# Decode pipeline retiming: index loads split between two issuing engines, prologue reordered, output bias added by accumulating DMA

A Trainium2 kernel in raw Bass for eight cores, reviewed for correctness before it was run.

## The reference

~~~python
import numpy as np
import jax
import jax.numpy as jnp
def _softmax(x, axis=-1):
    return jax.nn.softmax(x, axis=axis)
def _gelu(x):
    return jax.nn.gelu(x, approximate=True)
def _silu(x):
    return jax.nn.silu(x)
def _sigmoid(x):
    return jax.nn.sigmoid(x)
def _layernorm(x, axis=-1, eps=1e-5):
    m = jnp.mean(x, axis=axis, keepdims=True)
    v = jnp.var(x, axis=axis, keepdims=True)
    return (x - m) / jnp.sqrt(v + eps)
def _scatter_add(tgt, idx, src, axis=0):
    return tgt.at[idx].add(src)
def _segment_sum(src, seg, n):
    return jax.ops.segment_sum(src, seg, n)
kernel_name = 'mk_prb_d1_jaxref_2048_a8fe0f'
def setup_inputs(seed: int = 0):
    np.random.seed(seed)
    _w = jnp.asarray
    def _L0_attn_setup():
        import jax, jax.numpy as jnp
        import numpy as np
        D_MODEL = 2048
        N_HEADS = 16
        D_K = D_MODEL // N_HEADS
        EPS = 1e-06
        key = jax.random.key(seed)
        ks = jax.random.split(key, 9)
        s = 1.0 / np.sqrt(D_MODEL)
        return {'x': jax.random.normal(ks[0], (4, 4096, D_MODEL), dtype=jnp.float32), 'Wq': jax.random.normal(ks[1], (D_MODEL, D_MODEL), dtype=jnp.float32) * s, 'bq': jnp.zeros((D_MODEL,), dtype=jnp.float32), 'Wk': jax.random.normal(ks[2], (D_MODEL, D_MODEL), dtype=jnp.float32) * s, 'bk': jnp.zeros((D_MODEL,), dtype=jnp.float32), 'Wv': jax.random.normal(ks[3], (D_MODEL, D_MODEL), dtype=jnp.float32) * s, 'bv': jnp.zeros((D_MODEL,), dtype=jnp.float32), 'Wo': jax.random.normal(ks[4], (D_MODEL, D_MODEL), dtype=jnp.float32) * s, 'bo': jnp.zeros((D_MODEL,), dtype=jnp.float32)}
    _L0_attn_in = _L0_attn_setup()
    def _L0_ffn_setup():
        import jax, jax.numpy as jnp
        import numpy as np
        HIDDEN = 2048
        INTER = 5504
        LUT_SIZE = 16
        def _ghost_linear(x, idx, lut):
            w = lut[idx]
            return jnp.einsum('bsh,oh->bso', x, w)
        key = jax.random.key(seed)
        k_x, k_lut, k_g, k_u, k_d = jax.random.split(key, 5)
        x = jax.random.normal(k_x, (2, 4096, HIDDEN), dtype=jnp.float32)
        lut = jax.random.normal(k_lut, (LUT_SIZE,), dtype=jnp.float32) * 0.02
        gate_idx = jax.random.randint(k_g, (INTER, HIDDEN), 0, LUT_SIZE, dtype=jnp.int32)
        up_idx = jax.random.randint(k_u, (INTER, HIDDEN), 0, LUT_SIZE, dtype=jnp.int32)
        down_idx = jax.random.randint(k_d, (HIDDEN, INTER), 0, LUT_SIZE, dtype=jnp.int32)
        return {'x': x, 'lut': lut, 'gate_idx': gate_idx, 'up_idx': up_idx, 'down_idx': down_idx}
    _L0_ffn_in = _L0_ffn_setup()
    _d = {
        "L0_attn_x": _L0_attn_in["x"],
        "L0_attn_Wq": _L0_attn_in["Wq"],
        "L0_attn_bq": _L0_attn_in["bq"],
        "L0_attn_Wk": _L0_attn_in["Wk"],
        "L0_attn_bk": _L0_attn_in["bk"],
        "L0_attn_Wv": _L0_attn_in["Wv"],
        "L0_attn_bv": _L0_attn_in["bv"],
        "L0_attn_Wo": _L0_attn_in["Wo"],
        "L0_attn_bo": _L0_attn_in["bo"],
        "L0_ffn_lut": _L0_ffn_in["lut"],
        "L0_ffn_gate_idx": _L0_ffn_in["gate_idx"],
        "L0_ffn_up_idx": _L0_ffn_in["up_idx"],
        "L0_ffn_down_idx": _L0_ffn_in["down_idx"],
    }
    _x0 = _d["L0_attn_x"]
    _d["L0_attn_x"] = jax.random.normal(jax.random.fold_in(jax.random.key(seed), 1), (2, 4096, 2048), dtype=_x0.dtype)
    del _x0
    return _d
def reference(L0_attn_x, L0_attn_Wq, L0_attn_bq, L0_attn_Wk, L0_attn_bk, L0_attn_Wv, L0_attn_bv, L0_attn_Wo, L0_attn_bo, L0_ffn_lut, L0_ffn_gate_idx, L0_ffn_up_idx, L0_ffn_down_idx):
    def _L0_attn_ref(x, Wq, bq, Wk, bk, Wv, bv, Wo, bo):
        import jax, jax.numpy as jnp
        import numpy as np
        D_MODEL = 2048
        N_HEADS = 16
        D_K = D_MODEL // N_HEADS
        EPS = 1e-06
        b, n, _ = x.shape
        h, d = (N_HEADS, D_K)
        def proj(W, bias):
            y = jnp.einsum('bnm,dm->bnd', x, W) + bias
            return y.reshape(b, n, h, d).transpose(0, 2, 1, 3)
        Q = jax.nn.relu(proj(Wq, bq))
        K = jax.nn.relu(proj(Wk, bk))
        V = proj(Wv, bv)
        pos = jnp.arange(n, dtype=x.dtype)
        decay = jnp.exp(-pos / n)[None, None, :, None]
        Q = Q * decay
        K = K * decay
        KV = jnp.einsum('bhnd,bhne->bhde', K, V)
        Ksum = K.sum(axis=2)
        Z = 1.0 / (jnp.einsum('bhnd,bhd->bhn', Q, Ksum)[..., None] + EPS)
        out = jnp.einsum('bhnd,bhde->bhne', Q, KV) * Z
        out = out.transpose(0, 2, 1, 3).reshape(b, n, h * d)
        return jnp.einsum('bnm,dm->bnd', out, Wo) + bo
    def _L0_ffn_ref(x, lut, gate_idx, up_idx, down_idx):
        import jax, jax.numpy as jnp
        import numpy as np
        HIDDEN = 2048
        INTER = 5504
        LUT_SIZE = 16
        def _ghost_linear(x, idx, lut):
            w = lut[idx]
            return jnp.einsum('bsh,oh->bso', x, w)
        gate = _ghost_linear(x, gate_idx, lut)
        up = _ghost_linear(x, up_idx, lut)
        h = jax.nn.silu(gate) * up
        return _ghost_linear(h, down_idx, lut)
    x = L0_attn_x
    xn = _layernorm(x, axis=-1)
    x = x + _L0_attn_ref(xn, L0_attn_Wq, L0_attn_bq, L0_attn_Wk, L0_attn_bk, L0_attn_Wv, L0_attn_bv, L0_attn_Wo, L0_attn_bo) + _L0_ffn_ref(xn, L0_ffn_lut, L0_ffn_gate_idx, L0_ffn_up_idx, L0_ffn_down_idx)
    return x
~~~

## The kernel before

This version passed the check below.

Parts that the change does not touch are left out, as marked.

~~~python
import contextlib
import numpy as np
import ml_dtypes
import concourse.bass as bass
import concourse.mybir as mybir
from concourse.bass_utils import run_bass_kernel_spmd
F32 = mybir.dt.float32
BF16 = mybir.dt.bfloat16
I8 = mybir.dt.int8
I32 = mybir.dt.int32
U16 = mybir.dt.uint16
U8 = mybir.dt.uint8
AF = mybir.ActivationFunctionType
ALU = mybir.AluOpType
D = 2048
H = 16
S = 4096
T = 1024
NT = 32
OT = 8
DC = 16
IC = 43
NG = 2 * IC
NK = 3 * IC
NU = 4 * NT
NS = 3
WCH = 16
NW3 = 6
LN_EPS = 1e-5
Z_EPS = 1e-6
# ... lines 31 to 34 left out
def first_unit(t):
    return t if t < OT else 32 + 4 * (t - OT)
def vec_pairs(k):
    if k < 32:
        return 0 if k % 4 == 0 else 1
# ... lines 40 to 44 left out
def act_planes(k):
    return 8 - vec_pairs(k)
def ring_no(k, i):
    return 7 * k + (i - 1, i, i if i < VEC2 else i + 1)[vec_pairs(k)]
def min_needs(k, m):
    return PL0[k] + (m + 2, m + 1, m + 1 if m < VEC2 else m)[vec_pairs(k)]
VEC2 = 5
PL0 = [0]
for _k in range(NK):
    PL0.append(PL0[-1] + act_planes(_k))
PL_ALL = PL0[NK]
def planes_by_unit():
    out, n = [], PL_PRO
    for u in range(NU):
        if u >= 4:
            n += 2 if u < 6 else (4 if u % (5 if u < 72 else 8) == 0 else 3)
        out.append(n)
    return out
PL_PRO = 8
PL_A = planes_by_unit()
PL_Q = [PL_A[-1] + 25 * (g + 1) // 16 for g in range(2 * H)]
KS = 0
while PL0[KS + 2] <= PL_Q[-1]:
    KS += 2
PL_G = [PL_Q[-1] + 6 * (ic + 1) for ic in range(IC)]
PL_D = [PL_G[-1] + 36 + 44 * q for q in range(4)]
NCH = WCH + IC
NEV = NCH - 8 - (WCH - 1) + 1
def tile_at(planes):
    return max(k for k in range(NK + 1) if PL0[k] <= planes)
PRE_K = [tile_at(PL_G[-1]) + d for d in (2, 8, 15, 22)]
GRP = [(0, 3), (3, 3), (6, 3), (9, 3), (12, 2), (14, 2)]
def build():
    nc = bass.Bass("TRN2", target_bir_lowering=False, dynamic_dma_scratch_size=4096)
    xb = nc.dram_tensor("xb", [S, D], F32, kind="ExternalInput").ap()
    wk = nc.dram_tensor("wk", [4, 128, DC * 512], F32, kind="ExternalInput").ap()
    wv = nc.dram_tensor("wv", [4, 128, DC * 512], F32, kind="ExternalInput").ap()
    wq = nc.dram_tensor("wq", [4, 128, DC * 512], F32, kind="ExternalInput").ap()
    wo = nc.dram_tensor("wo", [4, 128, WCH * 512], F32, kind="ExternalInput").ap()
    bk = nc.dram_tensor("bk", [128, D], F32, kind="ExternalInput").ap()
    bv = nc.dram_tensor("bv", [128, D], F32, kind="ExternalInput").ap()
    bq = nc.dram_tensor("bq", [128, H], F32, kind="ExternalInput").ap()
    bo = nc.dram_tensor("bo", [128, D], F32, kind="ExternalInput").ap()
    gidx = nc.dram_tensor("gidx", [NK, 128, 2 * D], I8, kind="ExternalInput").ap()
    lut16 = nc.dram_tensor("lut16", [1, 16], F32, kind="ExternalInput").ap()
    dkc = nc.dram_tensor("dkc", [128, NT], F32, kind="ExternalInput").ap()
    epc = nc.dram_tensor("epc", [128, OT], F32, kind="ExternalInput").ap()
    eye_in = nc.dram_tensor("eye_in", [128, 128], BF16, kind="ExternalInput").ap()
    y = nc.dram_tensor("y", [T, D], F32, kind="ExternalOutput").ap()
    wh = nc.dram_tensor("wh", [NK, 128, D], BF16, kind="Internal").ap()
    es = contextlib.ExitStack()
    with es:
        def sb(stack, name, shape, dt):
            return stack.enter_context(nc.sbuf_tensor(name, shape, dt))
        def ps(name, shape, dt):
            return es.enter_context(nc.psum_tensor(name, shape, dt))
        def sem(name):
            return es.enter_context(nc.semaphore(name))
# ... lines 103 to 121 left out
        ksum = sb(es, "ksum", [128, H], F32)
        epc_sb = sb(es, "epc_sb", [128, OT], F32)
        zz = sb(es, "zz", [128, 4], F32)
        hi = sb(es, "hi", [128, 8], F32)
# ... lines 126 to 132 left out
        w3r = [sb(es, f"w3r{i}", [128, D], BF16) for i in range(NW3)]
        xoB = [sb(es, f"xo{i}", [128, 512], F32) for i in (4, 5, 6, 7)]
        gi = [sb(es, f"gi{i}", [128, 2 * D], I8) for i in range(2)]
        pln = [sb(es, f"pln{i}", [128, D], U16) for i in range(NS)]
        wdec = [sb(es, f"wdec{i}", [128, D], U16) for i in range(2)]
# ... lines 138 to 154 left out
        esS.close()
        xts = [xt0] + xt12 + [xt3]
        xns = [xn0] + xn12
        esQ = contextlib.ExitStack()
        wq_bf = sb(esQ, "wq_bf", [128, 4, DC, 512], BF16)
        QT = sb(esQ, "QT", [128, H, T], BF16)
        OTs = sb(esQ, "OTs", [128, H, T], BF16)
# ... lines 162 to 165 left out
        esQ.close()
        esF = contextlib.ExitStack()
        hT = sb(esF, "hT", [128, IC, T], BF16)
        wo_s0 = sb(esF, "wo_s0", [128, 8, 512], BF16)
        sb(esF, "pad_f", [128, 1024], BF16)
        sb(esF, "pad_f0", [128, H, T], BF16)
        wring = [sb(esF, f"wring{i}", [128, D], BF16) for i in range(3)]
        sb(esF, "pad_f1", [128, 2048], BF16)
        wo_s1 = sb(esF, "wo_s1", [128, 8, 512], BF16)
        sb(esF, "pad_f2", [128, 16], BF16)
        silu = [sb(esF, f"silu{i}", [128, 512], F32) for i in range(2)]
        bo_q = sb(esF, "bo_q", [128, 512], F32)
        esF.close()
        esD = contextlib.ExitStack()
        sb(esD, "pad_d0", [128, IC + 5, T], BF16)
        sb(esD, "pad_d1", [128, H, T], BF16)
        wo_s2 = sb(esD, "wo_s2", [128, 8, 512], BF16)
        xo = [sb(esD, f"xo{i}", [128, 512], F32) for i in range(4)] + xoB
        esD.close()
        wos = [wo_s0, wo_s1, wo_s2]
        kvb = [ps(f"kvb{i}", [128, 512], F32) for i in range(5)]
        pp = [ps(f"pp{i}", [128, 512], F32) for i in range(2)]
        with nc.psum_tensor("ps_t", [128, 8, 128], BF16) as ps_t:
# ... lines 189 to 199 left out
        s_eye = sem("s_eye")
        s_dk = sem("s_dk")
        s_bq = sem("s_bq")
        s_bk0 = sem("s_bk0")
        s_bk = sem("s_bk")
        s_bv = sem("s_bv")
# ... lines 206 to 209 left out
        s_sc8 = sem("s_sc8")
        s_x = [sem(f"s_x{i}") for i in range(4)]
        s_wk0 = [sem(f"s_wk0{i}") for i in range(4)]
        s_wv0 = [sem(f"s_wv0{i}") for i in range(4)]
        s_wk = [sem(f"s_wk{i}") for i in range(4)]
        s_wv = [sem(f"s_wv{i}") for i in range(4)]
        s_wq = [sem(f"s_wq{i}") for i in range(4)]
        s_var = sem("s_var")
        s_sq = sem("s_sq")
# ... lines 219 to 223 left out
        s_xe = sem("s_xe")
        s_k = sem("s_k")
        s_v = sem("s_v")
        s_kv = sem("s_kv")
        s_ke = sem("s_ke")
        s_ve = sem("s_ve")
        s_gis = [sem(f"s_gis{i}") for i in range(2)]
        s_gi = [sem(f"s_gi{i}") for i in range(2)]
        s_whs = [sem(f"s_whs{i}") for i in range(2)]
        s_e = sem("s_e")
# ... lines 234 to 246 left out
        s_si = sem("s_si")
        s_h = sem("s_h")
        s_wos = [sem(f"s_wos{i}") for i in range(3)]
        s_w3 = [sem(f"s_w3{i}") for i in range(NW3)]
        s_ch = sem("s_ch")
        s_d = sem("s_d")
        s_bo = sem("s_bo")
        s_xo = [sem(f"s_xo{i}") for i in range(8)]
        s_pre = sem("s_pre")
        s_ye = sem("s_ye")
        s_y = [sem(f"s_y{i}") for i in range(8)]
        def x_slot(t):
            return t % 4 if t < OT else 0
        def x_round(t):
            return t // 4 + 1 if t < OT else 3 + (t - OT)
        def xn_slot(t):
            return t % 3 if t < OT else 0
        def xT(t, dc):
            if t < OT:
                return xown[:, dc, t * 128 : (t + 1) * 128]
            return xmid[t % 2][:, dc, :]
        def xT_half(t, g):
            return xown[:, g * 8 : (g + 1) * 8, t * 128 : (t + 1) * 128]
        def dec_idx(eng, k):
            if k >= 2:
                eng.wait_ge(s_pl, PL0[k - 1])
                if vec_pairs(k - 2):
                    eng.wait_ge(s_mn, 7 * (k - 2) + (1, 1, VEC2 + 1)[vec_pairs(k - 2)])
            eng.dma_start(out=gi[k % 2][:], in_=gidx[k, :, :]).then_inc((s_gis if k < KS + 2 else s_gi)[k % 2], 16)
        def dec_out(eng, k):
            eng.wait_ge(s_mn, 7 * (k + 1))
            eng.dma_start(out=wh[k, :, :], in_=wdec[k % 2][:].bitcast(BF16)).then_inc((s_whs if k < KS else s_wh)[k % 2], 16)
        def wh_done(eng, k):
            if k < KS:
                eng.wait_ge(s_whs[k % 2], 16 * (k // 2 + 1))
            else:
                eng.wait_ge(s_wh[k % 2], 16 * ((k - KS) // 2 + 1))
        act_at = [0, 0]
        def dec_act(scalar, upto):
            while PL0[act_at[0]] + act_at[1] < min(upto, PL_ALL):
                k, i = act_at
                if i == 0:
                    scalar.wait_ge(s_e, k + 1)
                if i == 0 and vec_pairs(k) == 0:
                    if k >= 2:
                        wh_done(scalar, k - 2)
                    out = wdec[k % 2]
                else:
# ... lines 295 to 297 left out
                    out = pln[n % NS]
                p = i if vec_pairs(k) else (i + 7) % 8
                scalar.activation(out[:], gi[k % 2][:].bitcast(BF16), AF.Abs, bias=bi8[:, p : p + 1],
                                  scale=sc8[:, p : p + 1]).then_inc(s_pl, 1)
                act_at[1] += 1
                if act_at[1] == act_planes(k):
                    act_at[0], act_at[1] = k + 1, 0
        def dec_code(vector, k):
            w32 = gi[k % 2][:].bitcast(I32)
            if k < KS + 2:
                vector.wait_ge(s_gis[k % 2], 16 * (k // 2 + 1))
            else:
                vector.wait_ge(s_gi[k % 2], 16 * ((k - KS) // 2))
            vector.tensor_scalar(w32, w32, 0x0E010E01, 0x30003000, ALU.bitwise_and,
                                 ALU.bitwise_or).then_inc(s_e, 1)
        def dec_pair(vector, k, i, w):
            vector.drain()
            vector.tensor_scalar(w[:].bitcast(I32), gi[k % 2][:].bitcast(I32), swi[:, i : i + 1], None,
                                 ALU.bitwise_xor)
            vector.drain()
            vector.tensor_scalar(w[:], w[:], hi[:, i : i + 1], lo[:, i : i + 1], ALU.mult, ALU.max)
        dve_at = [0]
        def dec_dve(vector, upto):
            while dve_at[0] < 7 * NK:
                k, m = divmod(dve_at[0], 7)
                need = min_needs(k, m)
                if need > upto:
                    return
                if m == 2 and k + 1 < NK:
                    dec_code(vector, k + 1)
                if m == 4 and k + 1 < NK and vec_pairs(k + 1):
                    if k >= 1:
                        wh_done(vector, k - 1)
                    dec_pair(vector, k + 1, 7, wdec[(k + 1) % 2])
                if m == VEC2 and vec_pairs(k) == 2:
                    dec_pair(vector, k, 6, pln[(7 * k + m) % NS])
                else:
                    vector.wait_ge(s_pl, need)
                if m > 0 or vec_pairs(k):
                    vector.drain()
                vector.tensor_tensor(wdec[k % 2][:], wdec[k % 2][:], pln[(7 * k + m) % NS][:],
                                     ALU.min).then_inc(s_mn, 1)
                dve_at[0] += 1
        def ln_root(scalar, t):
            scalar.wait_ge(s_var, t + 1)
            scalar.activation(sdev[:], mv[:, 1:2], AF.Sqrt, bias=lneps[:, 0:1]).then_inc(s_sq, 1)
        def ln_stats(vector, t):
            x_t = xts[x_slot(t)]
            vector.wait_ge(s_x[x_slot(t)], 16 * x_round(t))
            for c in range(4):
                vector.bn_stats(st6[:, c, :], x_t[:, c * 512 : (c + 1) * 512])
            vector.drain()
            vector.bn_aggr(mv[:], st6[:])
            vector.drain().then_inc(s_var, 1)
        def ln_scale(vector, t):
            vector.wait_ge(s_sq, t + 1)
            if t >= 2:
# ... lines 355 to 360 left out
        def ln_norm_act(scalar, t):
            x_t, xn = xts[x_slot(t)], xns[xn_slot(t)]
            scalar.wait_ge(s_rs, t + 1)
            if t >= 3:
# ... lines 365 to 370 left out
        def own_evict_a(scalar, t):
            scalar.wait_ge(s_t, 2 * t + 1)
            scalar.copy(xT_half(t, 0), ps_t[:]).then_inc(s_xa, 1)
        def own_evict_b(eng, t):
            eng.wait_ge(s_t, 2 * t + 2)
            if t < 4:
                i = eng.copy(xT_half(t, 1), ps_u)
            else:
                i = eng.tensor_copy(xT_half(t, 1), ps_u)
            i.then_inc(s_xb, 1)
        def own_pe(tensor, t):
# ... lines 382 to 391 left out
        def ln_norm(vector, t):
# ... lines 393 to 396 left out
            if t > OT:
                vector.wait_ge(s_xe, 16 * (t - OT))
            for g in range(2):
                vector.tensor_scalar(xn[:, g * 1024 : (g + 1) * 1024],
# ... lines 401 to 403 left out
        def xT_dma(sync, p):
# ... lines 405 to 407 left out
            sync.dma_start_transpose(xmid[p % 2][:], xns[xn_slot(p)][:]).then_inc(s_xe, 16)
        def k_mm(tensor, u, nxt=None):
            t, j = unit(u)
            if u < 8:
# ... lines 412 to 417 left out
            if t >= OT and j == 0:
                tensor.wait_ge(s_xe, 16 * (t - OT + 1))
            if t == 0 and j > 0:
                tensor.wait_ge(s_wk[j], 64)
            kb = kbank[u % 3] if u < 8 else kpair[u % 2]
            for dc in range(DC):
                if u == 0 and dc % 4 == 0:
                    tensor.wait_ge(s_wk0[dc // 4], 16)
                if nxt is not None and dc == 8:
                    own_pe(tensor, nxt)
                i = tensor.matmul(kb[:], xT(t, dc), wk_bf[:, j, dc, :],
                                  start=(dc == 0), stop=(dc == DC - 1))
            i.then_inc(s_k, 1)
        def v_mm(tensor, u, nxt=None):
            t, j = unit(u)
            if t == 0 and j > 0:
# ... lines 434 to 443 left out
            i.then_inc(s_v, 1)
        def k_evict(vector, u):
            t, j = unit(u)
            kb = kbank[u % 3] if u < 8 else kpair[u % 2]
            vector.wait_ge(s_k, u + 1)
            vector.tensor_tensor(ktmp[:], kb[:], bk_bf[:, j * 512 : (j + 1) * 512], ALU.add)
            vector.drain()
            if u >= 2:
                vector.wait_ge(s_kv, u - 1)
            vector.tensor_scalar(kbuf[u % 2][:], ktmp[:], 0.0, dk_sb[:, t : t + 1],
                                 ALU.max, ALU.mult).then_inc(s_ke, 1)
        def v_evict(scalar, u):
            scalar.wait_ge(s_v, u + 1)
            if u >= 2:
# ... lines 458 to 482 left out
        def kv_evict_last(vector):
            vector.scalar_tensor_tensor(KV_sb[:, 15, 0:125], bv_sb[:, 1920:2045], ksum[:, 15:16],
                                        kvb[0][:, 387:512], ALU.mult, ALU.add)
            vector.scalar_tensor_tensor(KV_sb[:, 15, 125:128], bv_sb[:, 2045:2048], ksum[:, 15:16],
                                        kvb[1][:, 387:390], ALU.mult, ALU.add)
            vector.tensor_copy(KV_sb[:, :, 128], ksum[:])
        def o_mm(tensor, t, g):
# ... lines 490 to 499 left out
        def o_norm(vector, t, g):
            h0, n = GRP[g]
            po = obank[g % 2][:, 0 : 129 * n].rearrange("p (a b) -> p a b", a=n)
            vector.wait_ge(s_z, 6 * t + g + 1)
            if t == 0 and g == 0:
                vector.wait_ge(s_ep, 16)
            vector.tensor_scalar(zz[:, 0:n], po[:, :, 128], epc_sb[:, t : t + 1], None, ALU.add)
            vector.drain()
            vector.reciprocal(zz[:, 0:n], zz[:, 0:n])
            vector.drain()
            if g == 0 and t > 0:
                vector.wait_ge(s_ot, 2 * t)
            vector.tensor_tensor(aO[:, h0 * 128 : (h0 + n) * 128].rearrange("p (a b) -> p a b", a=n),
# ... lines 513 to 524 left out
        def wo_free(n):
            return NEV * (n // 2) + 1 + n % 2
        def w3_wait(eng, n):
            q, ic = divmod(4 * n + 3, IC)
            if ic < IC - 8:
                eng.wait_ge(s_ch, NEV * q + ic + 3)
            else:
                eng.wait_ge(s_d, 8 * (q + 1))
        with nc.Block() as blk:
            @blk.sync
            def _(sync):
                sync.dma_start(out=lut_s[:], in_=lut16).then_inc(s_lut, 16)
                sync.dma_start(out=xts[0][:], in_=xb[0:128, :]).then_inc(s_x[0], 16)
                sync.dma_start(out=eye_sb[:], in_=eye_in).then_inc(s_eye, 16)
                sync.dma_start(out=dk_sb[:], in_=dkc).then_inc(s_dk, 16)
                dec_idx(sync, 0)
                for t in range(1, 4):
                    sync.dma_start(out=xts[t][:], in_=xb[t * 128 : (t + 1) * 128, :]).then_inc(s_x[t], 16)
                dec_idx(sync, 1)
                sync.dma_start(out=bq_sb[:], in_=bq).then_inc(s_bq, 16)
                sync.dma_start(out=epc_sb[:], in_=epc).then_inc(s_ep, 16)
                for t in range(4, OT + 1):
                    sync.wait_ge(s_xn, 2 * (t - 3))
                    sync.dma_start(out=xts[x_slot(t)][:],
                                   in_=xb[t * 128 : (t + 1) * 128, :]).then_inc(s_x[x_slot(t)], 16)
                kd = 0
                for u in range(4, NU):
                    p, r = OT + (u - 28) // 4, (u - 28) % 4
                    if u >= 28 and r == 1 and p < NT:
                        xT_dma(sync, p)
                        if p + 1 < NT:
                            sync.dma_start(out=xts[0][:],
                                           in_=xb[(p + 1) * 128 : (p + 2) * 128, :]).then_inc(s_x[0], 16)
                    while PL0[kd + 1] <= PL_A[u]:
                        dec_idx(sync, kd + 2)
                        dec_out(sync, kd)
                        kd += 1
                sync.wait_ge(s_xn, 2 * NT)
                sync.dma_start(out=bv_sb[:], in_=bv).then_inc(s_bv, 16)
                while kd < KS:
                    dec_idx(sync, kd + 2)
                    dec_out(sync, kd)
                    kd += 1
                for k in range(NG):
                    ic, m = divmod(k, 2)
                    wh_done(sync, k)
                    if k == 0:
# ... lines 572 to 578 left out
                    sync.dma_start(out=wring[k % 3][:], in_=wh[k, :, :]).then_inc(s_wr[k % 3], 16)
                n3 = 0
                for q in range(4):
                    if q == 0:
                        sync.wait_ge(s_u, NG)
                        sync.wait_ge(s_h, NG)
                    else:
                        sync.wait_ge(s_pre, 8 * q)
                    sync.dma_start(out=bo_q[:], in_=bo[:, q * 512 : (q + 1) * 512]).then_inc(s_bo, 16)
                    for t in range(8):
                        if q > 0:
                            sync.wait_ge(s_y[t], 16 * q)
                        sync.dma_start(out=xo[t][:],
                                       in_=xb[t * 128 : (t + 1) * 128,
                                              q * 512 : (q + 1) * 512]).then_inc(s_xo[t], 16)
                    last = IC if q == 3 else NW3 + (q * IC + IC - 8 - 4) // 4
                    while n3 < last:
                        if n3 >= NW3:
                            w3_wait(sync, n3 - NW3)
# ... lines 598 to 602 left out
                    for t in range(8):
                        sync.wait_ge(s_ye, 8 * q + t + 1)
                        sync.dma_start(out=y[t * 128 : (t + 1) * 128, q * 512 : (q + 1) * 512],
                                       in_=xo[t][:]).then_inc(s_y[t], 16)
                for t in range(8):
                    sync.wait_ge(s_y[t], 16 * 4)
            @blk.gpsimd
            def _(gpsimd):
                gpsimd.memset(ones_r[:], 1.0)
                gpsimd.memset(lneps[:], LN_EPS)
                for i in range(8):
                    gpsimd.memset(ebase[:, i : i + 1], float(2.0 ** (38 - 4 * i)))
                for i in range(2):
                    gpsimd.memset(vbuf[i][:, :, 128:129], 1.0)
                gpsimd.drain().then_inc(s_cst, 1)
                for c in range(4):
                    gpsimd.dma_start(out=wk_bf[:, 0, 4 * c : 4 * c + 4, :],
                                     in_=wk[0, :, c * 2048 : (c + 1) * 2048]).then_inc(s_wk0[c], 16)
                gpsimd.dma_start(out=bk_bf[:, 0:512], in_=bk[:, 0:512]).then_inc(s_bk0, 16)
                gpsimd.wait_ge(s_x[2], 16)
                for c in range(4):
                    gpsimd.dma_start(out=wv_bf[:, 0, 4 * c : 4 * c + 4, :],
                                     in_=wv[0, :, c * 2048 : (c + 1) * 2048]).then_inc(s_wv0[c], 16)
                for j in range(1, 4):
                    if j == 1:
                        gpsimd.wait_ge(s_x[1], 32)
                    elif j == 3:
                        gpsimd.wait_ge(s_xn, 2 * OT)
                    for c in range(4):
                        gpsimd.dma_start(out=wk_bf[:, j, 4 * c : 4 * c + 4, :],
                                         in_=wk[j, :, c * 2048 : (c + 1) * 2048]).then_inc(s_wk[j], 16)
                    if j == 1:
                        gpsimd.dma_start(out=bk_bf[:, 512:2048], in_=bk[:, 512:2048]).then_inc(s_bk, 16)
                    elif j == 3:
                        gpsimd.wait_ge(s_t, 2 * OT)
                    for c in range(4):
                        gpsimd.dma_start(out=wv_bf[:, j, 4 * c : 4 * c + 4, :],
                                         in_=wv[j, :, c * 2048 : (c + 1) * 2048]).then_inc(s_wv[j], 16)
                for j in range(4):
                    gpsimd.wait_ge(s_k, 125 + j)
                    for c in range(4):
                        gpsimd.dma_start(out=wq_bf[:, j, 4 * c : 4 * c + 4, :],
                                         in_=wq[j, :, c * 2048 : (c + 1) * 2048]).then_inc(s_wq[j], 16)
                for k in range(KS, NK):
                    if k + 2 < NK:
                        dec_idx(gpsimd, k + 2)
                    dec_out(gpsimd, k)
                    if k == tile_at(PL_G[36]):
                        for i in range(2):
                            gpsimd.wait_ge(s_oT, 2 * OT)
                            gpsimd.dma_start(out=wos[i][:], in_=wo[0, :, i * 4096 : (i + 1) * 4096]).then_inc(s_wos[i], 16)
                    for q in range(4):
                        if k == PRE_K[q]:
                            if q < 3:
                                for i in range(2):
                                    s = 2 * (q + 1) + i
                                    if s == 2:
                                        gpsimd.wait_ge(s_u, NG)
                                    else:
                                        gpsimd.wait_ge(s_ch, wo_free(s - 3))
                                    gpsimd.dma_start(out=wos[s % 3][:],
                                                     in_=wo[q + 1, :, i * 4096 : (i + 1) * 4096]).then_inc(s_wos[s % 3], 16)
                            gpsimd.wait_ge(s_bo, 16 * (q + 1))
                            for t in range(8):
                                gpsimd.wait_ge(s_xo[t], 16 * (q + 1))
                                gpsimd.tensor_tensor(xo[t][:], xo[t][:], bo_q[:],
                                                     ALU.add).then_inc(s_pre, 1)
            @blk.scalar
            def _(scalar):
                scalar.wait_ge(s_lut, 16)
                scalar.copy(lut_b[:], lut_s[:]).then_inc(s_lb, 1)
                scalar.wait_ge(s_cst, 1)
                for t in range(4):
                    ln_root(scalar, t)
                    ln_norm_act(scalar, t)
                    if t > 0:
                        scalar.wait_ge(s_sc8, 1)
                        dec_act(scalar, t + 1)
                    own_evict_a(scalar, t)
                    own_evict_b(scalar, t)
                ln_root(scalar, 4)
                ln_norm_act(scalar, 4)
                dec_act(scalar, 6)
                v_evict(scalar, 0)
                own_evict_a(scalar, 4)
                ln_root(scalar, 5)
                dec_act(scalar, 7)
                v_evict(scalar, 1)
                ln_norm_act(scalar, 5)
                v_evict(scalar, 2)
                dec_act(scalar, 8)
                ln_root(scalar, 6)
                own_evict_a(scalar, 5)
                v_evict(scalar, 3)
                ln_norm_act(scalar, 6)
                for u in range(4, NU):
                    if u in (4, 5):
                        own_evict_a(scalar, u + 2)
                    if u == 4:
                        ln_root(scalar, 7)
                        ln_norm_act(scalar, 7)
                    if u > 28 and u % 4 == 1 and u < NU - 4:
                        dec_act(scalar, PL_A[u - 1] + 1)
                        ln_root(scalar, OT + (u - 28) // 4)
                    dec_act(scalar, PL_A[u])
                    v_evict(scalar, u)
                dec_act(scalar, PL_Q[-1])
                for ic in range(IC):
                    for h2 in range(2):
                        dec_act(scalar, PL_G[ic] - (4, 2)[h2])
                        scalar.wait_ge(s_g, 2 * ic + h2 + 1)
                        if ic > 0:
                            scalar.wait_ge(s_h, 2 * ic + h2 - 1)
                        scalar.activation(silu[h2][:], bank[(4 * ic + h2) % 6][:],
                                          AF.Silu).then_inc(s_si, 1)
                    dec_act(scalar, PL_G[ic])
                dec_act(scalar, PL_ALL)
            @blk.vector
            def _(vector):
# ... lines 722 to 725 left out
                vector.drain()
                vector.tensor_scalar(patm[:], patf[:], 2048.0, None, ALU.is_lt)
                vector.drain()
                vector.scalar_tensor_tensor(patd[:], patf[:], 32768.0, patm[:], ALU.subtract, ALU.mult)
# ... lines 730 to 732 left out
                pr = patf[:].rearrange("p (a b) -> p a b", b=2)
                vector.tensor_tensor(sc8[:], pr[:, :, 0], pr[:, :, 1], ALU.add)
                vector.drain()
                vector.wait_ge(s_cst, 1)
# ... lines 737 to 745 left out
                vector.scalar_tensor_tensor(swt[:], swi[:], 16, swi[:], ALU.logical_shift_left, ALU.bitwise_or)
                vector.drain()
                for i in (6, 7):
                    vector.tensor_scalar(swi[:, i : i + 1], swt[:, i : i + 1],
                                         0x30003000 + i * 0x02000200, None, ALU.bitwise_or)
                vector.drain().then_inc(s_sc8, 1)
                dec_code(vector, 0)
                for t in range(4):
                    ln_stats(vector, t)
                    ln_scale(vector, t)
                    if t > 0:
                        dec_dve(vector, t + 1)
                    if t == 2:
                        vector.wait_ge(s_bk0, 16)
                        vector.wait_ge(s_dk, 16)
                    if t >= 2:
                        k_evict(vector, t - 2)
                ln_stats(vector, 4)
                ln_scale(vector, 4)
                dec_dve(vector, 6)
                own_evict_b(vector, 4)
                ln_stats(vector, 5)
                ln_scale(vector, 5)
                dec_dve(vector, 7)
                k_evict(vector, 2)
                ln_stats(vector, 6)
                k_evict(vector, 3)
                ln_scale(vector, 6)
                dec_dve(vector, 8)
                own_evict_b(vector, 5)
                for u in range(4, NU):
                    if u == 8:
                        vector.wait_ge(s_bk, 16)
                    p, r = OT + (u - 28) // 4, (u - 28) % 4
                    if u == 4:
                        ln_stats(vector, 7)
                    if u in (4, 5):
                        own_evict_b(vector, u + 2)
                    if u == 4:
                        ln_scale(vector, 7)
                    k_evict(vector, u)
                    if u not in (4, 5):
                        dec_dve(vector, PL_A[u - 1] + 1)
                        if u >= 28 and p < NT:
                            if r == 0:
                                ln_stats(vector, p)
                            elif r == 1:
                                ln_norm(vector, p)
                    dec_dve(vector, PL_A[u])
                vector.wait_ge(s_bq, 16)
                for g in range(2 * H):
                    h, h2 = divmod(g, 2)
                    vector.wait_ge(s_q, g + 1)
                    vector.tensor_scalar(QT[:, h, h2 * 512 : (h2 + 1) * 512], qbank[g % 3][:],
                                         bq_sb[:, h : h + 1], 0.0, ALU.add, ALU.max).then_inc(s_qe, 1)
                    if g == 0:
                        vector.wait_ge(s_kv, NU)
                        for b in range(5):
                            vector.tensor_copy(
# ... lines 805 to 811 left out
                    elif g == 16:
                        kv_evict_last(vector)
                        vector.drain().then_inc(s_kvs, 1)
                    dec_dve(vector, PL_Q[g])
                for ic in range(IC):
                    t, s = divmod(ic - 2, 4)
                    for h2 in range(2):
                        dec_dve(vector, PL_G[ic] - (3, 1)[h2])
                        vector.wait_ge(s_si, 2 * ic + h2 + 1)
                        vector.wait_ge(s_u, 2 * ic + h2 + 1)
                        vector.tensor_tensor(hT[:, ic, h2 * 512 : (h2 + 1) * 512], silu[h2][:],
                                             bank[(4 * ic + 2 + h2) % 6][:], ALU.mult).then_inc(s_h, 1)
                        if 0 <= t < OT:
                            if s < 3:
                                o_norm(vector, t, 2 * s + h2)
                            else:
                                oT_evict(vector, t, h2)
                for q in range(4):
                    dec_dve(vector, PL_D[q] if q < 3 else PL_ALL)
                    for t in range(8):
                        vector.wait_ge(s_d, 8 * q + t + 1)
                        vector.wait_ge(s_pre, 8 * q + t + 1)
                        vector.tensor_tensor(xo[t][:], dbank[t][:], xo[t][:], ALU.add).then_inc(s_ye, 1)
                        if t % 2:
                            dec_dve(vector, min(PL_D[q] + t, PL_ALL))
            @blk.tensor
            def _(tensor):
                tensor.wait_ge(s_lb, 1)
# ... lines 840 to 844 left out
                for t in range(3):
                    k_mm(tensor, t, t + 1)
                k_mm(tensor, 3)
                v_mm(tensor, 0, 4)
                v_mm(tensor, 1)
                kv_mm(tensor, 0)
                v_mm(tensor, 2)
                kv_mm(tensor, 1)
                v_mm(tensor, 3, 5)
                kv_mm(tensor, 2)
                for u in range(4, NU):
                    k_mm(tensor, u, u + 2 if u < 6 else None)
                    v_mm(tensor, u)
                    kv_mm(tensor, u - 1)
                tensor.wait_ge(s_ke, NU - 1)
                for h in range(H):
                    j, c0 = h // 4, (h % 4) * 128
                    if h % 4 == 0:
                        tensor.wait_ge(s_wq[j], 64)
                    for h2 in range(2):
                        g = 2 * h + h2
                        if g == 1:
                            tensor.wait_ge(s_ke, NU)
                        elif g >= 3:
                            tensor.wait_ge(s_qe, g - 2)
                        for dc in range(DC):
                            i = tensor.matmul(qbank[g % 3][:], wq_bf[:, j, dc, c0 : c0 + 128],
                                              xown[:, dc, h2 * 512 : (h2 + 1) * 512],
                                              start=(dc == 0), stop=(dc == DC - 1))
                        i.then_inc(s_q, 1)
                        if g == 0:
                            kv_mm(tensor, NU - 1)
                tensor.wait_ge(s_kvs, 1)
                for ic in range(IC):
                    for m in range(2):
                        k = 2 * ic + m
                        tensor.wait_ge(s_wr[k % 3], 16 * (k // 3 + 1))
                        for h2 in range(2):
# ... lines 883 to 893 left out
                            t, s = divmod(ic - 2, 4)
                            if m == 1 and 0 <= t < OT:
                                if s < 3:
                                    o_mm(tensor, t, 2 * s + h2)
# ... lines 898 to 900 left out
                for q in range(4):
# ... lines 902 to 917 left out
                    for t in range(8):
                        if q == 0:
                            if t == 0:
                                tensor.wait_ge(s_oT, 2 * OT)
                            if t in (0, 1, 6, 7):
                                tensor.wait_ge(s_h, NG - 3 + (0, 1, 0, 0, 0, 0, 2, 3)[t])
# ... lines 924 to 940 left out
_NC_CACHE = [None]
# ... lines 942 to 993 left out
~~~

## The change

The change smooths the weight-decode pipeline around the attention prologue. Vector-built planes and index coding move to other steps, fewer planes are decoded before unit 4, and the transposes of own tiles 6 and 7 move into the V matmuls. Index loads from tile 10 on are issued by gpsimd, so they no longer queue behind sync's stores. The output bias is added into the `xo` tiles by accumulating DMAs instead of gpsimd adds, which removes the `bo_q` buffer and its semaphore.

~~~diff
--- before.py
+++ after.py
@@ -47,9 +47,9 @@
 def ring_no(k, i):
     return 7 * k + (i - 1, i, i if i < VEC2 else i + 1)[vec_pairs(k)]
 def min_needs(k, m):
     return PL0[k] + (m + 2, m + 1, m + 1 if m < VEC2 else m)[vec_pairs(k)]
-VEC2 = 5
+VEC2 = 2
 PL0 = [0]
 for _k in range(NK):
     PL0.append(PL0[-1] + act_planes(_k))
 PL_ALL = PL0[NK]
@@ -59,9 +59,10 @@
         if u >= 4:
             n += 2 if u < 6 else (4 if u % (5 if u < 72 else 8) == 0 else 3)
         out.append(n)
     return out
-PL_PRO = 8
+PL_PRO = 6
+KW = 8
 PL_A = planes_by_unit()
 PL_Q = [PL_A[-1] + 25 * (g + 1) // 16 for g in range(2 * H)]
 KS = 0
 while PL0[KS + 2] <= PL_Q[-1]:
@@ -71,9 +72,9 @@
 NCH = WCH + IC
 NEV = NCH - 8 - (WCH - 1) + 1
 def tile_at(planes):
     return max(k for k in range(NK + 1) if PL0[k] <= planes)
-PRE_K = [tile_at(PL_G[-1]) + d for d in (2, 8, 15, 22)]
+PRE_K = [tile_at(PL_G[-1]) + d for d in (2, 10, 17, 24)]
 GRP = [(0, 3), (3, 3), (6, 3), (9, 3), (12, 2), (14, 2)]
 def build():
     nc = bass.Bass("TRN2", target_bir_lowering=False, dynamic_dma_scratch_size=4096)
     xb = nc.dram_tensor("xb", [S, D], F32, kind="ExternalInput").ap()
@@ -173,9 +174,8 @@
         sb(esF, "pad_f1", [128, 2048], BF16)
         wo_s1 = sb(esF, "wo_s1", [128, 8, 512], BF16)
         sb(esF, "pad_f2", [128, 16], BF16)
         silu = [sb(esF, f"silu{i}", [128, 512], F32) for i in range(2)]
-        bo_q = sb(esF, "bo_q", [128, 512], F32)
         esF.close()
         esD = contextlib.ExitStack()
         sb(esD, "pad_d0", [128, IC + 5, T], BF16)
         sb(esD, "pad_d1", [128, H, T], BF16)
@@ -249,11 +249,10 @@
         s_wos = [sem(f"s_wos{i}") for i in range(3)]
         s_w3 = [sem(f"s_w3{i}") for i in range(NW3)]
         s_ch = sem("s_ch")
         s_d = sem("s_d")
-        s_bo = sem("s_bo")
         s_xo = [sem(f"s_xo{i}") for i in range(8)]
-        s_pre = sem("s_pre")
+        s_pre = [sem(f"s_pre{i}") for i in range(8)]
         s_ye = sem("s_ye")
         s_y = [sem(f"s_y{i}") for i in range(8)]
         def x_slot(t):
             return t % 4 if t < OT else 0
@@ -271,9 +270,9 @@
             if k >= 2:
                 eng.wait_ge(s_pl, PL0[k - 1])
                 if vec_pairs(k - 2):
                     eng.wait_ge(s_mn, 7 * (k - 2) + (1, 1, VEC2 + 1)[vec_pairs(k - 2)])
-            eng.dma_start(out=gi[k % 2][:], in_=gidx[k, :, :]).then_inc((s_gis if k < KS + 2 else s_gi)[k % 2], 16)
+            eng.dma_start(out=gi[k % 2][:], in_=gidx[k, :, :]).then_inc((s_gis if k < KW + 2 else s_gi)[k % 2], 16)
         def dec_out(eng, k):
             eng.wait_ge(s_mn, 7 * (k + 1))
             eng.dma_start(out=wh[k, :, :], in_=wdec[k % 2][:].bitcast(BF16)).then_inc((s_whs if k < KS else s_wh)[k % 2], 16)
         def wh_done(eng, k):
@@ -303,12 +302,12 @@
                 if act_at[1] == act_planes(k):
                     act_at[0], act_at[1] = k + 1, 0
         def dec_code(vector, k):
             w32 = gi[k % 2][:].bitcast(I32)
-            if k < KS + 2:
+            if k < KW + 2:
                 vector.wait_ge(s_gis[k % 2], 16 * (k // 2 + 1))
             else:
-                vector.wait_ge(s_gi[k % 2], 16 * ((k - KS) // 2))
+                vector.wait_ge(s_gi[k % 2], 16 * ((k - KW) // 2))
             vector.tensor_scalar(w32, w32, 0x0E010E01, 0x30003000, ALU.bitwise_and,
                                  ALU.bitwise_or).then_inc(s_e, 1)
         def dec_pair(vector, k, i, w):
             vector.drain()
@@ -322,11 +321,11 @@
                 k, m = divmod(dve_at[0], 7)
                 need = min_needs(k, m)
                 if need > upto:
                     return
-                if m == 2 and k + 1 < NK:
+                if m == 4 and k + 1 < NK:
                     dec_code(vector, k + 1)
-                if m == 4 and k + 1 < NK and vec_pairs(k + 1):
+                if m == 6 and k + 1 < NK and vec_pairs(k + 1):
                     if k >= 1:
                         wh_done(vector, k - 1)
                     dec_pair(vector, k + 1, 7, wdec[(k + 1) % 2])
                 if m == VEC2 and vec_pairs(k) == 2:
@@ -536,10 +535,12 @@
                 sync.dma_start(out=lut_s[:], in_=lut16).then_inc(s_lut, 16)
                 sync.dma_start(out=xts[0][:], in_=xb[0:128, :]).then_inc(s_x[0], 16)
                 sync.dma_start(out=eye_sb[:], in_=eye_in).then_inc(s_eye, 16)
                 sync.dma_start(out=dk_sb[:], in_=dkc).then_inc(s_dk, 16)
+                sync.dma_start(out=xts[1][:], in_=xb[128:256, :]).then_inc(s_x[1], 16)
                 dec_idx(sync, 0)
-                for t in range(1, 4):
+                for t in (2, 3):
+                    sync.wait_ge(s_wk0[2 * t - 3], 16)
                     sync.dma_start(out=xts[t][:], in_=xb[t * 128 : (t + 1) * 128, :]).then_inc(s_x[t], 16)
                 dec_idx(sync, 1)
                 sync.dma_start(out=bq_sb[:], in_=bq).then_inc(s_bq, 16)
                 sync.dma_start(out=epc_sb[:], in_=epc).then_inc(s_ep, 16)
@@ -555,15 +556,15 @@
                         if p + 1 < NT:
                             sync.dma_start(out=xts[0][:],
                                            in_=xb[(p + 1) * 128 : (p + 2) * 128, :]).then_inc(s_x[0], 16)
                     while PL0[kd + 1] <= PL_A[u]:
-                        dec_idx(sync, kd + 2)
+                        if kd < KW:
+                            dec_idx(sync, kd + 2)
                         dec_out(sync, kd)
                         kd += 1
                 sync.wait_ge(s_xn, 2 * NT)
                 sync.dma_start(out=bv_sb[:], in_=bv).then_inc(s_bv, 16)
                 while kd < KS:
-                    dec_idx(sync, kd + 2)
                     dec_out(sync, kd)
                     kd += 1
                 for k in range(NG):
                     ic, m = divmod(k, 2)
@@ -581,11 +582,8 @@
                 for q in range(4):
                     if q == 0:
                         sync.wait_ge(s_u, NG)
                         sync.wait_ge(s_h, NG)
-                    else:
-                        sync.wait_ge(s_pre, 8 * q)
-                    sync.dma_start(out=bo_q[:], in_=bo[:, q * 512 : (q + 1) * 512]).then_inc(s_bo, 16)
                     for t in range(8):
                         if q > 0:
                             sync.wait_ge(s_y[t], 16 * q)
                         sync.dma_start(out=xo[t][:],
@@ -637,13 +635,22 @@
                         gpsimd.wait_ge(s_t, 2 * OT)
                     for c in range(4):
                         gpsimd.dma_start(out=wv_bf[:, j, 4 * c : 4 * c + 4, :],
                                          in_=wv[j, :, c * 2048 : (c + 1) * 2048]).then_inc(s_wv[j], 16)
-                for j in range(4):
-                    gpsimd.wait_ge(s_k, 125 + j)
-                    for c in range(4):
-                        gpsimd.dma_start(out=wq_bf[:, j, 4 * c : 4 * c + 4, :],
-                                         in_=wq[j, :, c * 2048 : (c + 1) * 2048]).then_inc(s_wq[j], 16)
+                kd = KW
+                for u in range(8, NU):
+                    if u >= 124:
+                        j = u - 124
+                        gpsimd.wait_ge(s_k, u + 1)
+                        for c in range(4):
+                            gpsimd.dma_start(out=wq_bf[:, j, 4 * c : 4 * c + 4, :],
+                                             in_=wq[j, :, c * 2048 : (c + 1) * 2048]).then_inc(s_wq[j], 16)
+                    while kd < KS and PL0[kd + 1] <= PL_A[u]:
+                        dec_idx(gpsimd, kd + 2)
+                        kd += 1
+                while kd < KS:
+                    dec_idx(gpsimd, kd + 2)
+                    kd += 1
                 for k in range(KS, NK):
                     if k + 2 < NK:
                         dec_idx(gpsimd, k + 2)
                     dec_out(gpsimd, k)
@@ -661,52 +668,51 @@
                                     else:
                                         gpsimd.wait_ge(s_ch, wo_free(s - 3))
                                     gpsimd.dma_start(out=wos[s % 3][:],
                                                      in_=wo[q + 1, :, i * 4096 : (i + 1) * 4096]).then_inc(s_wos[s % 3], 16)
-                            gpsimd.wait_ge(s_bo, 16 * (q + 1))
                             for t in range(8):
                                 gpsimd.wait_ge(s_xo[t], 16 * (q + 1))
-                                gpsimd.tensor_tensor(xo[t][:], xo[t][:], bo_q[:],
-                                                     ALU.add).then_inc(s_pre, 1)
+                                gpsimd.dma_start(out=xo[t][:], in_=bo[:, q * 512 : (q + 1) * 512],
+                                                 accum_op=ALU.add).then_inc(s_pre[t], 16)
             @blk.scalar
             def _(scalar):
                 scalar.wait_ge(s_lut, 16)
                 scalar.copy(lut_b[:], lut_s[:]).then_inc(s_lb, 1)
                 scalar.wait_ge(s_cst, 1)
                 for t in range(4):
                     ln_root(scalar, t)
                     ln_norm_act(scalar, t)
-                    if t > 0:
+                    if t >= 2:
                         scalar.wait_ge(s_sc8, 1)
-                        dec_act(scalar, t + 1)
+                        dec_act(scalar, t)
                     own_evict_a(scalar, t)
                     own_evict_b(scalar, t)
                 ln_root(scalar, 4)
                 ln_norm_act(scalar, 4)
-                dec_act(scalar, 6)
+                dec_act(scalar, 4)
                 v_evict(scalar, 0)
                 own_evict_a(scalar, 4)
+                dec_act(scalar, 5)
+                v_evict(scalar, 1)
                 ln_root(scalar, 5)
-                dec_act(scalar, 7)
-                v_evict(scalar, 1)
                 ln_norm_act(scalar, 5)
                 v_evict(scalar, 2)
-                dec_act(scalar, 8)
-                ln_root(scalar, 6)
+                dec_act(scalar, 6)
                 own_evict_a(scalar, 5)
                 v_evict(scalar, 3)
+                ln_root(scalar, 6)
                 ln_norm_act(scalar, 6)
                 for u in range(4, NU):
+                    if u > 28 and u % 4 == 1 and u < NU - 4:
+                        dec_act(scalar, PL_A[u - 1] + 1)
+                        ln_root(scalar, OT + (u - 28) // 4)
+                    dec_act(scalar, PL_A[u])
+                    v_evict(scalar, u)
                     if u in (4, 5):
                         own_evict_a(scalar, u + 2)
                     if u == 4:
                         ln_root(scalar, 7)
                         ln_norm_act(scalar, 7)
-                    if u > 28 and u % 4 == 1 and u < NU - 4:
-                        dec_act(scalar, PL_A[u - 1] + 1)
-                        ln_root(scalar, OT + (u - 28) // 4)
-                    dec_act(scalar, PL_A[u])
-                    v_evict(scalar, u)
                 dec_act(scalar, PL_Q[-1])
                 for ic in range(IC):
                     for h2 in range(2):
                         dec_act(scalar, PL_G[ic] - (4, 2)[h2])
@@ -748,44 +754,48 @@
                 for i in (6, 7):
                     vector.tensor_scalar(swi[:, i : i + 1], swt[:, i : i + 1],
                                          0x30003000 + i * 0x02000200, None, ALU.bitwise_or)
                 vector.drain().then_inc(s_sc8, 1)
+                ln_stats(vector, 0)
+                ln_scale(vector, 0)
+                ln_stats(vector, 1)
+                ln_scale(vector, 1)
                 dec_code(vector, 0)
-                for t in range(4):
-                    ln_stats(vector, t)
-                    ln_scale(vector, t)
-                    if t > 0:
-                        dec_dve(vector, t + 1)
-                    if t == 2:
-                        vector.wait_ge(s_bk0, 16)
-                        vector.wait_ge(s_dk, 16)
-                    if t >= 2:
-                        k_evict(vector, t - 2)
+                ln_stats(vector, 2)
+                ln_scale(vector, 2)
+                vector.wait_ge(s_bk0, 16)
+                vector.wait_ge(s_dk, 16)
+                k_evict(vector, 0)
+                ln_stats(vector, 3)
+                ln_scale(vector, 3)
+                dec_dve(vector, 3)
+                k_evict(vector, 1)
                 ln_stats(vector, 4)
                 ln_scale(vector, 4)
-                dec_dve(vector, 6)
+                dec_dve(vector, 4)
                 own_evict_b(vector, 4)
                 ln_stats(vector, 5)
+                dec_dve(vector, 5)
                 ln_scale(vector, 5)
-                dec_dve(vector, 7)
                 k_evict(vector, 2)
+                k_evict(vector, 3)
                 ln_stats(vector, 6)
-                k_evict(vector, 3)
+                own_evict_b(vector, 5)
                 ln_scale(vector, 6)
-                dec_dve(vector, 8)
-                own_evict_b(vector, 5)
+                dec_dve(vector, 6)
                 for u in range(4, NU):
                     if u == 8:
                         vector.wait_ge(s_bk, 16)
                     p, r = OT + (u - 28) // 4, (u - 28) % 4
-                    if u == 4:
-                        ln_stats(vector, 7)
+                    k_evict(vector, u)
                     if u in (4, 5):
+                        dec_dve(vector, PL_A[u] - 1)
+                        if u == 4:
+                            ln_stats(vector, 7)
                         own_evict_b(vector, u + 2)
-                    if u == 4:
-                        ln_scale(vector, 7)
-                    k_evict(vector, u)
-                    if u not in (4, 5):
+                        if u == 4:
+                            ln_scale(vector, 7)
+                    else:
                         dec_dve(vector, PL_A[u - 1] + 1)
                         if u >= 28 and p < NT:
                             if r == 0:
                                 ln_stats(vector, p)
@@ -829,9 +839,9 @@
                 for q in range(4):
                     dec_dve(vector, PL_D[q] if q < 3 else PL_ALL)
                     for t in range(8):
                         vector.wait_ge(s_d, 8 * q + t + 1)
-                        vector.wait_ge(s_pre, 8 * q + t + 1)
+                        vector.wait_ge(s_pre[t], 16 * (q + 1))
                         vector.tensor_tensor(xo[t][:], dbank[t][:], xo[t][:], ALU.add).then_inc(s_ye, 1)
                         if t % 2:
                             dec_dve(vector, min(PL_D[q] + t, PL_ALL))
             @blk.tensor
@@ -852,10 +862,10 @@
                 kv_mm(tensor, 1)
                 v_mm(tensor, 3, 5)
                 kv_mm(tensor, 2)
                 for u in range(4, NU):
-                    k_mm(tensor, u, u + 2 if u < 6 else None)
-                    v_mm(tensor, u)
+                    k_mm(tensor, u)
+                    v_mm(tensor, u, u + 2 if u < 6 else None)
                     kv_mm(tensor, u - 1)
                 tensor.wait_ge(s_ke, NU - 1)
                 for h in range(H):
                     j, c0 = h // 4, (h % 4) * 128
~~~

## The check

The check is the build for the chip, then a run in the instruction-level simulator with its race detector on. The run must end, and the outputs must be finite and agree with the reference within bounds. The ways it can end:

A. it passes
B. a data race: two accesses to the same memory (SBUF, PSUM or DRAM) that nothing orders, a PSUM bank conflict among them
C. a semaphore race: a wait that different increments can meet, or an increment or clear that is not ordered with a wait and can change what the wait sees
D. deadlock or hang: instructions wait on each other for ever, whether the build finds the cycle, the simulator stops, or the run times out
E. NaN or inf turns up in an output or on the way
F. wrong values: finite, but they differ from the reference by more than the check allows
G. a read of memory that was never written or still holds another tile's data, or an access out of bounds
H. the build refuses the kernel: no space, an operand or instruction that the hardware rules do not allow, or a check of the builder such as low-precision accumulation
I. the chip stops the program with an error

## The review, before the run

**Index loads.** `gi` has two slots.
- Sync issues tiles 0 and 1, then `kd+2` only under `if kd < KW`, which gives 2..9. Gpsimd starts at `kd = KW`, so it issues 10 and up. No tile is skipped or loaded twice.
- Tiles below `KW + 2` increment `s_gis`. Tiles 8 and 9 wait for 80, the fifth increment of each parity. Tiles 10 and 11 wait `s_gi` ≥ 16 and tile 12 waits 32. KW is even, so parity holds.
- Slot reuse is ordered by `wait_ge(s_pl, PL0[k - 1])` and the `s_mn` wait. With VEC2 = 2 that is 7(k-2)+3, after the minimum that follows the plane-6 read.

**Plane ring, NS = 3.** A two-pair tile uses ACT rings 0,1,3,4,5,6, and the vector engine fills ring 2 at `m == VEC2`. That slot's previous reader is the last minimum of tile k-1, and `dec_pair` begins with a drain. The scalar ring-wait lines are not shown; `ring_no` is consistent with `min_needs`.

**Decode progress.** `dec_code(k+1)` at m = 4 is reached at PL0[k+1]-2 planes. ACT's first plane of k+1 already needs about that much through the ring. With VEC2 = 2, ACT may lead by only two planes at i = 2 and 3. Phase A steps by at most 4, and from unit 5 on the vector engine's work in unit u never waits on `v_evict(u)`. In the FFN loop, both engines advance to the next bound without a cycle. `dec_pair` at m = 6 waits on `wh_done(k-1)`, which was issued earlier.

**Prologue.**
- Sync waits on `s_wk0[1]` and `s_wk0[3]`, which gpsimd loads before its own `s_x[2]` wait. There is no cycle.
- PL_A is 8, 10, 13, 16 for u = 4..7. Tile 0 ends at u = 4, and the vector engine codes tile 1 at `dec_dve(6)`, before ACT needs it for planes 9 and 10.
- `own_pe(6)` in `v_mm(4)` needs the normalisation of 6 and both evictions of 5, all before unit 4. `own_pe(7)` needs the unit-4 evictions and normalisation, which do not wait on `v_mm(5)`. `k_mm(6)` and `k_mm(7)` come later.
- `mv` and `sdev`: each `ln_scale(t)` still precedes `ln_stats(t+1)`.

**Back-to-back `k_evict(2)`, `k_evict(3)`.** The second rewrites `ktmp` with no drain after the first reads it. This is write-after-read on one in-order engine. The Trainium skill's VectorE page records stale same-engine reads only for read-after-write, and that pair keeps its drain. A strict detector is a residual risk.

**Bias accumulate.** The Trainium skill's DMA page allows accumulation only from GpSimd and requires the earlier access to be complete. Both hold: `wait_ge(s_xo[t], 16 * (q + 1))` precedes it, and vector waits `s_pre[t]` ≥ 16(q+1). Each `s_pre[t]` gets 16 per q. The store follows `s_ye`, and the next x load waits `s_y[t]`. Both sides are F32 [128, 512]. `bo_q` was last in its stack, so no address moves.

**PRE_K, the least trusted place.** PL_G[-1] is 396+50+258 = 704.
- Gpsimd stalls at tile K0+10, having issued the index load of K0+12. The vector engine finishes the q = 0 adds by about 704+41 planes, far below that limit. The q = 2 stall has the same margin.
- In the other direction, tile K0+10 must finish by 784, and K0+17 by 828. Six planes per tile would give at most 770 and 812; each tile with seven adds one.
- K0+24 must be at most 128, or the last bias never loads. The tail of `vec_pairs` is hidden. One pair through most of the FFN puts K0 around 99 to 103, which fits. An early switch to two pairs gives 105 and a hang.

**Numerics.** The same eight planes are minimised in another order, and the bias is still added in F32.

Chances: A 71%, B 8%, C 2%, D 10%, E 1%, F 2%, G 1%, H 4%, I 1%.

Forecast: A.

## The result

The version failed with a data race.

~~~text
RaceCondition: Single-core race (core 0)
WRITE(ktmp) without proper synchronization with prior op READ(ktmp) which is DVE instruction #69, but this WRITE is only synchronized with DVE instructions through #68.
Prior Instruction I-4235 : DVE TensorScalarPtr out=[dt.bfloat16@kbuf0_set:[[512, 128], [1, 512]]] in=[dt.float32@ktmp_set:[[512, 128], [1, 512]], 0, dt.float32@dk_sb_set+2:[[32, 128], [1, 1]]] op0=AluOpType.max reverse0=False op1=AluOpType.mult reverse1=False apply_transpose=False is_tensor_scalar_addr=False is_scalar_tensor_tensor=False is_tensor_tensor_scan=False negate_second_output=False  update:S[s_ke]++1
Current Instruction I-4237 : DVE TensorTensor out=[dt.float32@ktmp_set:[[512, 128], [1, 512]]] in=[dt.float32@pp0_set:[[512, 128], [1, 512]], dt.bfloat16@bk_bf_set:[[2048, 128], [1, 512]]] op=AluOpType.add 
~~~

## The repair

A later version passed the same check. Against the failing version:

~~~diff
--- before.py
+++ after.py
@@ -771,18 +771,19 @@
                 k_evict(vector, 1)
                 ln_stats(vector, 4)
                 ln_scale(vector, 4)
                 dec_dve(vector, 4)
                 own_evict_b(vector, 4)
                 ln_stats(vector, 5)
                 dec_dve(vector, 5)
                 ln_scale(vector, 5)
                 k_evict(vector, 2)
+                vector.drain()
                 k_evict(vector, 3)
                 ln_stats(vector, 6)
                 own_evict_b(vector, 5)
                 ln_scale(vector, 6)
                 dec_dve(vector, 6)
                 for u in range(4, NU):
                     if u == 8:
                         vector.wait_ge(s_bk, 16)
                     p, r = OT + (u - 28) // 4, (u - 28) % 4
~~~

## Why

The fault lies in the reordered vector prologue, over the single scratch buffer `ktmp`. The new order puts `k_evict(vector, 2)` directly before `k_evict(vector, 3)`; the change moved `ln_stats(vector, 6)` from between them to after both.

Inside `k_evict` the order is fixed:

1. `wait_ge(s_k, u + 1)`.
2. `tensor_tensor(ktmp[:], kb[:], bk_bf[...], ALU.add)`, which writes `ktmp`.
3. `vector.drain()`.
4. For u ≥ 2, `wait_ge(s_kv, u - 1)`.
5. `tensor_scalar(kbuf[u % 2][:], ktmp[:], 0.0, dk_sb[...])`, which reads `ktmp`.

The drain orders the write before the read of the same call. Nothing follows the read, so the caller must supply order before the next call writes `ktmp`. With the calls adjacent, the only thing between the read for u = 2 and the write for u = 3 is `wait_ge(s_k, 4)`. That wait is for the tensor engine's matmul, and the tool does not count it as ordering after the earlier read.

The message fits this pair:

- The prior instruction is a max-then-multiply from `ktmp` into `kbuf0`, with `dk_sb_set+2` and an increment of `s_ke`. That is step 5 with `kbuf[2 % 2]` and `t` = 2.
- The current instruction is an add into `ktmp` from `pp0` and `bk_bf`, which is step 2 of the next call.
- The read is DVE instruction #69. The write is ordered only through #68, so the last ordering point lies just before the read. That agrees with a drain placed before the read and none after it. Whether #68 is the add or the drain itself is not shown.

In the earlier, passing version the vector stream ran `k_evict(2)`, `ln_stats(6)`, `k_evict(3)`. `ln_stats` drains after its `bn_stats` loop and again after `bn_aggr`. Those drains ordered the `ktmp` reuse as a side effect. The change took this cover away.

The repair is one line, `vector.drain()` between the two calls. Under the checker's model it supplies the missing order: the read completes before the next add is issued. It leaves the checker on and adds real ordering, so it does not merely silence the check. The diff holds no other changed line.

The rest of the change is untouched by the repair and passed the check with it. This covers the split of index loads at `KW`, `VEC2 = 2`, the accumulating bias DMAs, the `PRE_K` steps and the moved transposes. None of them caused this failure, and none hid a second failure that the check finds.

A `wait_ge(s_ke, 3)` on the vector engine before the second add should also order the pair, and a second scratch buffer used in turn should remove the conflict between them; neither was run. The evidence does not show whether the unordered version would give wrong values, because the tool stopped on the ordering itself.

## On a chip

Nothing shown settles harm on a chip; the only objection on record is the checker's. The Trainium skill's VectorE page (DVE Perf Modes) gives measured stale data only for same-engine read-after-write; it also says that a next instruction which is not held starts before the pipe empties, and it reports no measurement of a write overtaking an earlier read between two instructions.

## The review in hindsight

The review found the exact place and named the cause, under "Back-to-back `k_evict(2)`, `k_evict(3)`", then chose A and gave B only 8%. The step that went wrong is the conclusion drawn from "This is write-after-read on one in-order engine", which is itself a true description.

It took issue order alone as likely to satisfy the race detector, and supported this with a page that speaks of stale data on silicon. What was asked was whether the check passes, and that page says nothing of how the check treats write-after-read.

The review was also inconsistent. For the plane ring it closed a write-after-read on the same engine by noting that "`dec_pair` begins with a drain". The same test on `ktmp` finds no drain between the `tensor_scalar` and the next `tensor_tensor`.

The diff showed it too: in the passing version `ln_stats(vector, 6)`, with two drains, stood between these calls, and the change moved it below both. "A strict detector is a residual risk" should have become the place of least trust. That title went to `PRE_K`, which passed unchanged in the repaired version.

## What to carry to other kernels

When a change reorders calls on one engine, list the scratch buffers that each helper shares with its next call, and find the drain, or the wait that shows the read complete, that separates the last read from the next write; a wait on another engine's work that had not itself waited for that read, such as `wait_ge(s_k, 4)` here, did not count. A helper that drains only between its own write and read leaves the reuse to whatever the caller places in between. When forecasting the check, judge same-engine write-after-read by the check's rules, and treat the chip as a separate question: this race detector did not accept program order on the vector engine, and one `drain()` satisfied it.
